# Reordering of the feed-forward work across TensorE, ScalarE and VectorE within one pipeline slot of a fused cross-attention and FFN kernel

A Trainium2 kernel in raw Bass, reviewed for correctness before it was run.

## The reference

~~~python
import numpy as np
import jax
import jax.numpy as jnp
def _softmax(x, axis=-1):
    return jax.nn.softmax(x, axis=axis)
def _gelu(x):
    return jax.nn.gelu(x, approximate=True)
def _silu(x):
    return jax.nn.silu(x)
def _sigmoid(x):
    return jax.nn.sigmoid(x)
def _layernorm(x, axis=-1, eps=1e-05):
    m = jnp.mean(x, axis=axis, keepdims=True)
    v = jnp.var(x, axis=axis, keepdims=True)
    return (x - m) / jnp.sqrt(v + eps)
def _scatter_add(tgt, idx, src, axis=0):
    return tgt.at[idx].add(src)
def _segment_sum(src, seg, n):
    return jax.ops.segment_sum(src, seg, n)
kernel_name = 'mk_xattn_ffn_d1_seqx_r2_6e580a'
def setup_inputs(seed: int=0):
    np.random.seed(seed)
    _w = jnp.asarray
    def _rec_inputs():
        import jax
        import jax.numpy as jnp
        _rk = jax.random.key(seed)
        x = -0.0002928 + 1 * jax.random.normal(jax.random.fold_in(_rk, 1), (4, 2048, 512), jnp.float32)
        _lenS = 2048 - jax.random.randint(jax.random.fold_in(_rk, 7), (4,), 0, max(1, 2048 // 4) + 1, jnp.int32)
        _lenS2 = 154 - jax.random.randint(jax.random.fold_in(_rk, 8), (4,), 0, max(1, 154 // 4) + 1, jnp.int32)
        _ctx_1024P = jax.random.normal(jax.random.fold_in(_rk, 11), (4, 16, 512), jnp.float32)
        _ctx_1024c = jax.random.dirichlet(jax.random.fold_in(_rk, 511), 0.3 * jnp.ones((16,), jnp.float32), (4, 154))
        _ctx_1024t = jnp.einsum('bsk,bkd->bsd', _ctx_1024c, _ctx_1024P)
        _ctx_1024t = _ctx_1024t * jax.lax.rsqrt(jnp.mean(jnp.square(_ctx_1024t)) + 1e-12) * 0.953939
        ctx_1024 = -1.39393e-06 + 0.999914 * (_ctx_1024t + 0.3 * jax.random.normal(jax.random.fold_in(_rk, 611), (4, 154, 512), jnp.float32))
        return (x, ctx_1024)
    x, ctx_1024 = _rec_inputs()
    def _L0_xattn_setup():
        import jax, jax.numpy as jnp
        import numpy as np
        import math
        D_MODEL = 512
        N_HEADS = 16
        key = jax.random.key(seed)
        ks = jax.random.split(key, 11)
        N, L, S = (2, 1024, 1024)
        d = D_MODEL
        s = 1.0 / math.sqrt(d)
        return {'queries': jax.random.normal(ks[0], (N, L, d), dtype=jnp.float32), 'keys': jax.random.normal(ks[1], (N, S, d), dtype=jnp.float32), 'values': jax.random.normal(ks[2], (N, S, d), dtype=jnp.float32), 'Wq': jax.random.normal(ks[3], (d, d), dtype=jnp.float32) * s, 'bq': jax.random.normal(ks[4], (d,), dtype=jnp.float32) * s, 'Wk': jax.random.normal(ks[5], (d, d), dtype=jnp.float32) * s, 'bk': jax.random.normal(ks[6], (d,), dtype=jnp.float32) * s, 'Wv': jax.random.normal(ks[7], (d, d), dtype=jnp.float32) * s, 'bv': jax.random.normal(ks[8], (d,), dtype=jnp.float32) * s, 'Wo': jax.random.normal(ks[9], (d, d), dtype=jnp.float32) * s, 'bo': jax.random.normal(ks[10], (d,), dtype=jnp.float32) * s}
    _L0_xattn_all = _L0_xattn_setup()
    _L0_xattn_in = {k: v for k, v in _L0_xattn_all.items() if k in ('Wq', 'bq', 'Wk', 'bk', 'Wv', 'bv', 'Wo', 'bo')}
    del _L0_xattn_all
    def _L0_ffn_setup():
        import jax, jax.numpy as jnp
        import numpy as np
        B, S, D_MODEL, D_HIDDEN = (4, 1024, 512, 2048)
        def act_quant(x):
            scale = 127.0 / jnp.clip(jnp.max(jnp.abs(x), axis=-1, keepdims=True), 1e-05)
            return jnp.clip(jnp.round(x * scale), -128, 127) / scale
        def weight_quant(w):
            scale = 1.0 / jnp.clip(jnp.mean(jnp.abs(w)), 1e-05)
            return jnp.clip(jnp.round(w * scale), -1, 1) / scale
        def bit_linear(x, w):
            xq = x + jax.lax.stop_gradient(act_quant(x) - x)
            wq = w + jax.lax.stop_gradient(weight_quant(w) - w)
            return jnp.einsum('bsd,hd->bsh', xq, wq)
        def depthwise_conv1d(x_bcl, w, b):
            y = jax.lax.conv_general_dilated(x_bcl, w, window_strides=(1,), padding=[(1, 1)], dimension_numbers=('NCH', 'OIH', 'NCH'), feature_group_count=x_bcl.shape[1])
            return y + b[None, :, None]
        key = jax.random.key(seed)
        ks = jax.random.split(key, 5)
        lim1 = 1.0 / np.sqrt(D_MODEL)
        lim2 = 1.0 / np.sqrt(D_HIDDEN)
        limc = 1.0 / np.sqrt(3.0)
        return {'x': jax.random.normal(ks[0], (B, S, D_MODEL), dtype=jnp.float32), 'w1': jax.random.uniform(ks[1], (D_HIDDEN, D_MODEL), jnp.float32, -lim1, lim1), 'conv_w': jax.random.uniform(ks[2], (D_HIDDEN, 1, 3), jnp.float32, -limc, limc), 'conv_b': jax.random.uniform(ks[3], (D_HIDDEN,), jnp.float32, -limc, limc), 'w2': jax.random.uniform(ks[4], (D_MODEL, D_HIDDEN), jnp.float32, -lim2, lim2)}
    _L0_ffn_all = _L0_ffn_setup()
    _L0_ffn_in = {k: v for k, v in _L0_ffn_all.items() if k in ('w1', 'conv_w', 'conv_b', 'w2')}
    del _L0_ffn_all
    return {'x': x, 'ctx_1024': ctx_1024, 'L0_xattn_Wq': _L0_xattn_in['Wq'], 'L0_xattn_bq': _L0_xattn_in['bq'], 'L0_xattn_Wk': _L0_xattn_in['Wk'], 'L0_xattn_bk': _L0_xattn_in['bk'], 'L0_xattn_Wv': _L0_xattn_in['Wv'], 'L0_xattn_bv': _L0_xattn_in['bv'], 'L0_xattn_Wo': _L0_xattn_in['Wo'], 'L0_xattn_bo': _L0_xattn_in['bo'], 'L0_ffn_w1': _L0_ffn_in['w1'], 'L0_ffn_conv_w': _L0_ffn_in['conv_w'], 'L0_ffn_conv_b': _L0_ffn_in['conv_b'], 'L0_ffn_w2': _L0_ffn_in['w2']}
def reference(x, ctx_1024, L0_xattn_Wq, L0_xattn_bq, L0_xattn_Wk, L0_xattn_bk, L0_xattn_Wv, L0_xattn_bv, L0_xattn_Wo, L0_xattn_bo, L0_ffn_w1, L0_ffn_conv_w, L0_ffn_conv_b, L0_ffn_w2):
    import jax
    import jax.numpy as jnp
    def _L0_xattn_ref(queries, keys, values, Wq, bq, Wk, bk, Wv, bv, Wo, bo):
        import jax, jax.numpy as jnp
        import numpy as np
        import math
        D_MODEL = 512
        N_HEADS = 16
        N, L, _ = queries.shape
        S = keys.shape[1]
        H = N_HEADS
        q = (queries @ Wq.T + bq).reshape(N, L, H, -1)
        k = (keys @ Wk.T + bk).reshape(N, S, H, -1)
        v = (values @ Wv.T + bv).reshape(N, S, H, -1)
        D = k.shape[-1]
        sm = jnp.einsum('nlhd,nshd->nlhs', q, k) / math.sqrt(D)
        causal_mask = jnp.triu(jnp.ones((L, S), dtype=bool), k=1)
        sm = jnp.where(causal_mask[None, :, None, :], -jnp.inf, sm)
        sm = jax.nn.softmax(sm, axis=-1)
        attn = jnp.einsum('nlhs,nshd->nlhd', sm, v)
        new_values = attn.reshape(N, L, H * D)
        return new_values @ Wo.T + bo
    def _L0_ffn_ref(x, w1, conv_w, conv_b, w2):
        import jax, jax.numpy as jnp
        import numpy as np
        B, S, D_MODEL, D_HIDDEN = (4, 1024, 512, 2048)
        def act_quant(x):
            scale = 127.0 / jnp.clip(jnp.max(jnp.abs(x), axis=-1, keepdims=True), 1e-05)
            return jnp.clip(jnp.round(x * scale), -128, 127) / scale
        def weight_quant(w):
            scale = 1.0 / jnp.clip(jnp.mean(jnp.abs(w)), 1e-05)
            return jnp.clip(jnp.round(w * scale), -1, 1) / scale
        def bit_linear(x, w):
            xq = x + jax.lax.stop_gradient(act_quant(x) - x)
            wq = w + jax.lax.stop_gradient(weight_quant(w) - w)
            return jnp.einsum('bsd,hd->bsh', xq, wq)
        def depthwise_conv1d(x_bcl, w, b):
            y = jax.lax.conv_general_dilated(x_bcl, w, window_strides=(1,), padding=[(1, 1)], dimension_numbers=('NCH', 'OIH', 'NCH'), feature_group_count=x_bcl.shape[1])
            return y + b[None, :, None]
        h = bit_linear(x, w1)
        h = depthwise_conv1d(h.transpose(0, 2, 1), conv_w, conv_b)
        h = h.transpose(0, 2, 1)
        h = jax.nn.silu(h)
        return bit_linear(h, w2)
    x = x + _L0_xattn_ref(_layernorm(x, axis=-1), ctx_1024, ctx_1024, L0_xattn_Wq, L0_xattn_bq, L0_xattn_Wk, L0_xattn_bk, L0_xattn_Wv, L0_xattn_bv, L0_xattn_Wo, L0_xattn_bo)
    x = x + _L0_ffn_ref(_layernorm(x, axis=-1), L0_ffn_w1, L0_ffn_conv_w, L0_ffn_conv_b, L0_ffn_w2)
    return x
_drawn_inputs = setup_inputs
def setup_inputs(seed=0):
    import zlib
    import numpy as np
    out = dict(_drawn_inputs(seed))
    spreads = {}
    factors = {'L0_xattn_bq': 6.479, 'L0_xattn_bk': 8.0}
    for name, (base, spread) in spreads.items():
        noise = np.random.default_rng([zlib.crc32(name.encode()), seed]).standard_normal(out[name].shape)
        drawn = base * np.exp(spread * noise) if base else spread * noise
        out[name] = jnp.asarray(drawn.astype(out[name].dtype))
    for name, factor in factors.items():
        out[name] = (out[name] * factor).astype(out[name].dtype)
    return out
~~~

## The kernel before

This version passed the check below.

Parts that the change does not touch are left out, as marked.

~~~python
from contextlib import ExitStack
import concourse.bass as bass
from concourse import mybir
ALU = mybir.AluOpType
ACT = mybir.ActivationFunctionType
AX = mybir.AxisListType
F32 = mybir.dt.float32
F16 = mybir.dt.float16
F8 = mybir.dt.float8e4
P = 128
HALF = 1536.0
ROUND = 1.5 * 2.0 ** 23
WS = 256.0
MASKED = -60000.0
EPS = 1e-5
QMAX = 127.0
def build(nc, x, ctx_in, Wq, bq, Wk, bk, Wv, bv, Wo, bo, w1, conv_w, conv_b, w2, out):
    NBATCH, L, D = x.shape
    S = ctx_in.shape[1]
    CH = w1.shape[0]
    HD = 32
    NG = D // P
    J = P // HD
    H = NG * J
    KT = D // P
    CT = CH // P
    TB = 512
    TT = TB // P
    BPB = L // TB
    NB = NBATCH * BPB
    S0, S1 = P, S - P
    SK = NBATCH * S
    SA = S0 + HD
    PAIR = 2 * S
    CG = CT // 4
    NS = NG * (J + 1)
# ... lines 37 to 39 left out
    kh_d = nc.dram_tensor("kh_scratch", (P, NG, SK), F16).ap()
    kl_d = nc.dram_tensor("kl_scratch", (P, NG, SK), F16).ap()
    v_d = nc.dram_tensor("v_scratch", (SK, D), F32).ap()
    def at(t, per, k):
        return t * per + k
    with ExitStack() as ctx:
        def sb(name, shape, dt):
            return ctx.enter_context(nc.sbuf_tensor(name, shape, dt))
        def sem(name):
            return ctx.enter_context(nc.semaphore(name))
# ... lines 50 to 107 left out
        ps = ctx.enter_context(nc.psum_tensor("ps", [P, 8, 512], F32))
        A = [ps[:, i, :] for i in range(6)]
        F = [ps[:, 6 + i, :] for i in range(2)]
# ... lines 111 to 136 left out
        V_AT = (0, 1, 2, 3, 0)
# ... lines 138 to 154 left out
        w_nat = sem("w_nat")
        w_tp = sem("w_tp")
        w_out = sem("w_out")
        w_cs = sem("w_cs")
        kb_in = sem("kb_in")
        kv_in = sem("kv_in")
        x_in = sem("x_in")
        ln1 = sem("ln1")
        pw1 = sem("pw1")
        xn_ok = sem("xn_ok")
        xt_ok = sem("xt_ok")
        xth = sem("xth")
        xtl = sem("xtl")
        q_ok = sem("q_ok")
        qh_ok = sem("qh_ok")
        ql_ok = sem("ql_ok")
        q_in = sem("q_in")
        sq_ok = sem("sq_ok")
        mx_ok = sem("mx_ok")
        mt_ok = sem("mt_ok")
        mtc = sem("mtc")
        m_in = sem("m_in")
        s_ok = sem("s_ok")
        e_ok = sem("e_ok")
        pv_ok = sem("pv_ok")
        o_ok = sem("o_ok")
        rz_ok = sem("rz_ok")
        rb_ok = sem("rb_ok")
        at_ok = sem("at_ok")
        ah_ok = sem("ah_ok")
        al_ok = sem("al_ok")
        op_ok = sem("op_ok")
        x2_ok = sem("x2_ok")
        ln2 = sem("ln2")
        pw2 = sem("pw2")
        xq_ok = sem("xq_ok")
        dgs_ok = sem("dgs_ok")
        xqt_ok = sem("xqt_ok")
        xqc = sem("xqc")
        sr_ok = sem("sr_ok")
        src = sem("src")
        edge = sem("edge")
        halo_ok = sem("halo_ok")
        h1_ok = sem("h1_ok")
        g_ok = sem("g_ok")
        c0_ok = sem("c0_ok")
        c1_ok = sem("c1_ok")
        c2_ok = sem("c2_ok")
        c2m_ok = sem("c2m_ok")
        c2p_ok = sem("c2p_ok")
        si_ok = sem("si_ok")
        pm_ok = sem("pm_ok")
        pmt_ok = sem("pmt_ok")
        fm = sem("fm")
        r2_ok = sem("r2_ok")
        r2c = sem("r2c")
        u_ok = sem("u_ok")
        v_ok = sem("v_ok")
        hq_ok = sem("hq_ok")
        y_ok = sem("y_ok")
        out_ok = sem("out_ok")
        stored = sem("stored")
        CONSTS = 17 + 3 + 2 + J + NG * (2 + J) + 1
        block = ctx.enter_context(nc.Block())
        SILUS = (range(0, 2), range(2, 4), range(4, 6), range(6, 8), range(8, 10), range(10, 12), range(12, CT))
        BY_DVE = (3, 5, 7, 11, 13, 15)
        TAP_POOL = (0, 1, 2, 3, 4, 5, 6, 8, 9, 10, 11, 12, 13)
        TAP_DVE = tuple(c for c in range(CT) if c not in TAP_POOL)
        BY_POOL = tuple(c for c in range(CT) if c not in BY_DVE)
        LASTU = 11
        def score_tiles(c):
            n = LASTU + 1
            return range(NS * c // n, NS * (c + 1) // n) if c < n else range(0)
        def slots(eng, slot):
            for s in range(-1, BPB - 1):
                slot(s, s % BPB, s // BPB)
            with eng.Fori(0, NBATCH - 1) as b:
                for j in range(BPB):
                    slot(b * BPB + (BPB - 1 + j), (BPB - 1 + j) % BPB, None, b)
            for s in range(NB - 1, NB + 2):
                slot(s, s % BPB, s // BPB)
        def s_is(s, n):
            return isinstance(s, int) and s == n
        def stages(s):
            if isinstance(s, int):
                return s + 1 < NB, 0 <= s < NB, 2 <= s
            return True, True, True
        @block.sync
        def _(sp):
            for i, W in enumerate((Wk, Wv, Wq, Wo)):
                sp.dma_start(wnat[:, i], W.rearrange("(i p) k -> p i k", p=P)).then_inc(w_ld[i], 16)
                if i == 0:
                    sp.dma_start(ctxm, ctx_in[:, 0:P, :].rearrange("b p d -> p b d")).then_inc(ctx_ld, 16)
                    sp.dma_start(ctxt, ctx_in[:, P:S, :].rearrange("b p d -> p b d")).then_inc(ctx_ld, 16)
            for i, b in enumerate((bq, bo, bk, bv)):
                sp.dma_start(osb[0:1, i, :], b.rearrange("(a d) -> a d", a=1)).then_inc(brow_in, 16)
            with nc.allow_non_contiguous_dma("conv weights, once"):
                sp.dma_start(cw[:], conv_w.rearrange("(c p) o k -> p c (o k)", p=P)).then_inc(small_in, 16)
                sp.dma_start(cb[:], conv_b.rearrange("(c p) -> p c", p=P)).then_inc(small_in, 16)
            sp.wait_ge(bias_ok, 3)
            low = pm[0:1, :, :].rearrange("p a t -> p (a t)").bitcast(F16).rearrange("p (a t) -> p a t", a=4)
            sp.dma_start(brow[1:2, :, :], low[:, 0:2]).then_inc(biaslo_in, 16)
            sp.dma_start(kvrow[1:2, :, :], low[:, 2:4]).then_inc(biaslo_in, 16)
            def load_x(t, ring):
                sp.dma_start(xr[:, ring], xf[bass.ds(t * TB, TB), :].rearrange("(i p) d -> p i d", p=P)
                             ).then_inc(x_in, 16)
            sp.wait_ge(su_tp, 2 * KT)
            load_x(0, 0)
            for k in range(NG):
                sp.wait_ge(su_kvl, 2 * (k + 1))
                kb = khl[:, (k % 2) * 2 * SK:(k % 2 + 1) * 2 * SK]
                sp.dma_start(kh_d[:, k, :], kb[:, 0:SK]).then_inc(k_out[k % 2], 16)
                sp.dma_start(kl_d[:, k, :], kb[:, SK:2 * SK]).then_inc(k_out[k % 2], 16)
                if k == 0:
                    sp.wait_ge(su_tp, 2 * KT + 4 * KT)
                c = slice(k * CG, (k + 1) * CG)
                sp.dma_start(w1nat[:, c], w1.rearrange("(c p) k -> p c k", p=P)[:, c]).then_inc(w_nat, 16)
            sp.wait_ge(su_kvh, 2 * NG + 1)
            for b in range(NBATCH):
                sp.dma_start(v_d[b * S + P:(b + 1) * S, :], vsb[b * HD:b * HD + S1, V_AT[0], :]).then_inc(v_out[0], 16)
            for b in range(NBATCH):
                sp.wait_ge(su_kvh, 2 * NG + 1 + b + 1)
                sp.dma_start(v_d[b * S:b * S + P, :], vsb[:, V_AT[b + 1], :]).then_inc(v_out[1], 16)
            for q in k_out + v_out:
                sp.wait_ge(q, 64)
            sp.wait_ge(const_ok, CONSTS)
            def fetch_kb(b):
                for j in range(J):
                    sp.dma_start(kB[j * HD:(j + 1) * HD, :, j * S:(j + 1) * S],
                                 kh_d[j * HD:(j + 1) * HD, :, bass.ds(b * S, S)]).then_inc(kb_in, 16)
            def fetch_kv(b):
                for j in range(J):
                    for part, src_d in enumerate((kh_d, kh_d, kl_d)):
                        sp.dma_start(kst[part * HD:(part + 1) * HD, j:H:J, 0:S],
                                     src_d[j * HD:(j + 1) * HD, :, bass.ds(b * S, S)]).then_inc(kv_in, 16)
                sp.dma_start(vm[:], v_d[bass.ds(b * S, P), :]).then_inc(kv_in, 16)
# ... lines 291 to 294 left out
            def slot(s, m, b_static, b=None):
                do_q, do_a, do_f = stages(s)
                nxt = None
                if m == BPB - 1 and do_q:
                    nxt = b + 1 if b is not None else b_static + 1
                if do_q:
                    if not isinstance(s, int) or s >= 3:
                        sp.wait_ge(stored, at(s, 16, -32))
# ... lines 303 to 310 left out
                if nxt is not None:
# ... lines 312 to 316 left out
                    fetch_kv(nxt)
                if do_q:
                    sp.wait_ge(qh_ok, at(s, NG, 2 * NG))
                    sp.wait_ge(ql_ok, at(s, NG, 2 * NG))
                    if do_a:
                        sp.wait_ge(s_ok, at(s, NS, NS))
                    for j in range(J):
                        for part, which in enumerate((0, 1, 0)):
                            sp.dma_start(qs[part * HD:(part + 1) * HD, j:H:J, :],
                                         qhl[j * HD:(j + 1) * HD, which, :, :]).then_inc(q_in, 16)
                    sp.wait_ge(mtc, at(s, 1, 2))
                    sp.dma_start(qs[3 * HD:3 * HD + 1, :, :], negmT[:]).then_inc(m_in, 16)
                if do_f:
                    sp.wait_ge(out_ok, at(s, 4, 4 * -1))
                    sp.dma_start(of[bass.ds((s - 2) * TB, TB), :].rearrange("(i p) d -> p i d", p=P),
# ... lines 332 to 343 left out
        def _(pool):
# ... lines 345 to 396 left out
            def slot(s, m, b_static, b=None):
                do_q, do_a, do_f = stages(s)
                for c in range(CT):
                    if do_q and c == 5:
                        pool.wait_ge(ln1, at(s, 7, 10))
                        gp.tensor_tensor(nw1[:, 1, :], nw1[:, 0, :], mhalf[:], ALU.pow).then_inc(pw1, 1)
                    if do_f and c in TAP_POOL:
                        pool.wait_ge(c1_ok, at(s, CT, c + 1 - 2 * CT))
                        n = len(TAP_POOL)
                        right = g[:, c % 4, 2:TB + 2]
                        gp.tensor_tensor(right, right, cw[:, c, 2:3].to_broadcast([P, TB]), ALU.mult).then_inc(c2m_ok, 1)
                        pool.wait_ge(c2m_ok, at(s, n, TAP_POOL.index(c) + 1 - 2 * n))
                        gp.tensor_tensor(h[:, c, :], h[:, c, :], right, ALU.add).then_inc(c2p_ok, 1)
                if do_a:
                    for k in range(NG):
                        pool.wait_ge(ah_ok, at(s, NG, k + 1))
                        gp.tensor_tensor(al(k), osb[:, k, :], ah(k), ALU.subtract).then_inc(al_ok, 1)
                if do_f:
                    pool.wait_ge(r2c, at(s, 1, -1))
                    for c in BY_POOL:
# ... lines 417 to 422 left out
        def _(pe):
            mm, tp = nc.tensor.matmul, nc.tensor.transpose
            pe.wait_ge(const_ok, CONSTS)
            def split_products(bank, terms, **kw):
                n = len(terms)
                for i, (a, b_) in enumerate(terms):
                    r = mm(bank, a, b_, start=i == 0, stop=i == n - 1, **kw)
# ... lines 430 to 511 left out
            def slot(s, m, b_static, b=None):
                do_q, do_a, do_f = stages(s)
                ffn_before = not isinstance(s, int) or s >= 3
                batch = None
# ... lines 516 to 565 left out
                def mm1_halo():
# ... lines 567 to 574 left out
                    r.then_inc(halo_ok, 1)
                def mm1(c):
                    if c == 1:
                        pe.wait_ge(edge, at(s, 5, 4 - 10))
# ... lines 579 to 613 left out
                def project_out(i, k):
# ... lines 615 to 619 left out
                    bank = A[4 + i % 2]
                    for a, part in ((0, ah), (0, al), (1, ah)):
                        mm(bank, part(k)[:, i * P:(i + 1) * P], WoT[:, a, k, :], start=k == 0 and a == 0 and part is ah, stop=False)
                    if k == KT - 1:
                        mm(bank, onesh[0:2, 0:P], brow[:, 1, :], start=False, stop=True).then_inc(op_ok, 1)
                def query_scores(i, k):
                    mq = (m + 1) % BPB
                    n = i * NG + k
                    if n == 0:
                        if m == BPB - 1:
                            pe.wait_ge(kb_in, at(b + 1 if b is not None else b_static + 1, 64, 64))
                        pe.wait_ge(qh_ok, at(s, NG, 2 * NG))
                        pe.wait_ge(ql_ok, at(s, NG, 2 * NG))
                    if n >= 2:
                        pe.wait_ge(mx_ok, at(s, 16, 16 + n - 1))
                    masked = mq == 0 and i < 2
                    for half in range(2):
                        bank = A[2 * (n % 2) + half][:, 0:PAIR]
                        r = mm(bank, qhl[:, 0, k, i * P:(i + 1) * P], kB[:, k, half * PAIR:(half + 1) * PAIR],
                               start=True, stop=not masked)
                        if masked:
                            r = mm(bank, identh[:], maskq[:, i].rearrange("p a s -> p (a s)"), start=False, stop=True)
                    r.then_inc(sq_ok, 1)
                def turn_maxima():
                    pe.wait_ge(mx_ok, at(s, 16, 32))
                    bank = halves(A[0], TB)
                    for i in range(TT):
                        r = tp(bank[0:H, i * P:(i + 1) * P], negm[:, i, :], identh[:])
                    r.then_inc(mt_ok, 1)
                def turn_xq():
                    for k in range(KT):
                        if k == 0:
                            pe.wait_ge(xq_ok, at(s, TT, TT))
                            if do_q:
                                pe.wait_ge(mx_ok, at(s, 16, 32))
                        bank = halves(A[2 + k], TB)
                        for i in range(TT):
                            r = tp(bank[:, i * P:(i + 1) * P], hlq(i)[:, k * P:(k + 1) * P], identh[:])
                        r.then_inc(xqt_ok, 1)
                    pe.wait_ge(dgs_ok, at(s, 1, 1))
                    for i in range(TT):
                        r = mm(A[1][:, i * P:(i + 1) * P], onesf[:], dgs[:, i, :], start=True, stop=True)
                    r.then_inc(sr_ok, 1)
                def turn_pm():
                    pe.wait_ge(pm_ok, at(s, 2, 2 - 4))
                    for i in range(TT):
                        for k in range(2):
                            r = tp(F[i // 2][:, (2 * (i % 2) + k) * P:(2 * (i % 2) + k + 1) * P], pm[:, k, i * P:(i + 1) * P], identf[:])
                    r.then_inc(pmt_ok, 1)
                def spread_scales():
                    pe.wait_ge(fm, at(s, 6, 6 - 12))
                    for i in range(TT):
                        r = mm(F[0][:, i * P:(i + 1) * P], onesf[:], dgr[:, i, :], start=True, stop=True)
                    r.then_inc(r2_ok, 1)
                def mm2(i, tiles=range(CT)):
                    bank = F[(i + 1) % 2]
                    if tiles[0] == 0:
                        if i == 0:
                            pe.wait_ge(hq_ok, at(s, CT, -CT))
                        if i >= 2:
                            pe.wait_ge(out_ok, at(s, 4, i - 1 - 8))
                        mm(bank, negh[0:1, :], csum2[:], start=True, stop=False)
                    for c in tiles:
                        r = mm(bank, hq(c)[:, i * P:(i + 1) * P], w2T[:, c, :], start=False, stop=c == CT - 1)
                    if tiles[-1] == CT - 1:
                        r.then_inc(y_ok, 1)
                for c in range(CT):
                    if do_f:
                        mm1(c)
                        if c == 0:
                            mm1_halo()
                    if do_a:
                        for i in score_tiles(c):
                            score(i)
                            if i >= 2:
                                pv(i - 2)
                        if c == LASTU + 1:
                            for i in range(NS - 2, NS):
                                pv(i)
                    if s_is(s, 0) and c == 8:
                        pe.wait_ge(w_step, 9)
                        w_sums(1)
                    if s_is(s, 1):
                        w_turn(1, c)
                        if c == CT - 1:
                            w_colsums(1)
                    if do_q and c == LASTU + 1:
                        turn_x(range(KT))
                    if s_is(s, -1):
                        if c == LASTU + 2:
                            for k in range(CT):
                                w_turn(0, k)
                            w_colsums(0)
                for k in range(NG):
                    if do_q:
                        project_q(k)
                    if do_a and k < 2:
                        spread_sums(2 * k)
                        spread_sums(2 * k + 1)
                for i in range(2):
                    if do_a:
                        for k in range(KT):
                            project_out(i, k)
                    if do_f:
                        if i == 0:
                            turn_pm()
                        else:
                            spread_scales()
                for i in range(TT):
                    for k in range(NG):
                        if do_q:
                            query_scores(i, k)
                        if do_a and i < 2:
                            project_out(i + 2, k)
                        if do_f and i >= 2:
                            mm2(0, range(2 * (NG * (i - 2) + k), 2 * (NG * (i - 2) + k) + 2))
                if do_q:
                    turn_maxima()
                if do_f:
                    mm2(1)
                    mm2(2)
                if do_a:
                    turn_xq()
                if do_f:
                    mm2(3)
            slot(-1, BPB - 1, -1)
            slot(0, 0, 0)
            slot(1, 1, 0)
            pe.wait_ge(w_step, 18)
            slot(2, 2, 0)
            with pe.Fori(0, NBATCH - 1) as b:
                for j in range(BPB):
                    slot(b * BPB + (BPB - 1 + j), (BPB - 1 + j) % BPB, None, b)
            for s in range(NB - 1, NB + 2):
                slot(s, s % BPB, s // BPB)
        @block.scalar
        def _(act):
# ... lines 757 to 789 left out
            def slot(s, m, b_static, b=None):
                do_q, do_a, do_f = stages(s)
                def exp(i):
                    act.wait_ge(s_ok, at(s, NS, i + 1))
# ... lines 794 to 804 left out
                def tap0(c):
# ... lines 806 to 809 left out
                        else:
                            act.wait_ge(y_ok, at(s, TT, -2 * TT))
                    nc.scalar.activation(h[:, c, :], g[:, c % 4, 0:TB], ACT.Identity, bias=cb[:, c:c + 1],
                                         scale=cw[:, c, 0:1]).then_inc(c0_ok, 1)
                def silu(c):
                    if c in TAP_POOL:
                        n = len(TAP_POOL)
                        act.wait_ge(c2p_ok, at(s, n, TAP_POOL.index(c) + 1 - 2 * n))
                    else:
                        n = len(TAP_DVE)
                        act.wait_ge(c2_ok, at(s, n, TAP_DVE.index(c) + 1 - 2 * n))
                    nc.scalar.activation(h[:, c, :], h[:, c, :], ACT.Silu).then_inc(si_ok, 1)
                def r2_copy():
                    act.wait_ge(r2_ok, at(s, 1, -1))
                    copy(r2[:], F[0]).then_inc(r2c, 1)
                def rounded(c):
                    if c in BY_DVE:
                        n = len(BY_DVE)
                        act.wait_ge(v_ok, at(s, n, BY_DVE.index(c) + 1 - 2 * n))
                    else:
                        n = len(BY_POOL)
                        act.wait_ge(u_ok, at(s, n, BY_POOL.index(c) + 1 - 2 * n))
                    copy(hq(c), h[:, c, :], bias=HALF).then_inc(hq_ok, 1)
                def normalise1():
                    act.wait_ge(ln1, at(s, 7, 14))
                    if do_a:
                        act.wait_ge(xt_ok, at(s, KT, KT))
                    else:
                        for q in k_out:
                            act.wait_ge(q, 64)
                    for i in range(TT):
                        nc.scalar.activation(xn[:, i, :], xr[:, (m + 1) % 4, i, :], ACT.Identity, bias=nb1[:, i:i + 1],
                                             scale=nw1[:, 2, i:i + 1]).then_inc(xn_ok, 1)
                def x_high(k):
                    act.wait_ge(xt_ok, at(s, KT, KT + k + 1))
                    if k == 0 and do_a:
                        act.wait_ge(q_ok, at(s, NG, NG))
                    copy(hl[:, 0, k, :], A[k]).then_inc(xth, 1)
                def q_high(k):
                    act.wait_ge(q_ok, at(s, NG, NG + k + 1))
                    if k == 0 and do_a:
                        act.wait_ge(q_in, at(s, 192, 192))
                    copy(qhl[:, 0, k, :], A[k], scale=1.0 / WS).then_inc(qh_ok, 1)
                def at_high(k):
                    act.wait_ge(at_ok, at(s, NG, k + 1))
                    copy(ah(k), osb[:, k, :]).then_inc(ah_ok, 1)
                for c in range(CT + 1):
                    if do_a:
                        for i in score_tiles(c):
                            exp(i)
                            if i % (J + 1) == 3 and i > J:
                                o_copy(i // (J + 1) - 1)
                    if do_f and c >= 1:
                        tap0(c - 1)
                    if do_q and c == 9:
                        normalise1()
                    if do_a and c == LASTU + 1:
                        o_copy(NG - 1)
                    if do_q and c == 13:
                        for k in range(KT):
                            x_high(k)
                    if do_f and c > LASTU:
                        for k in SILUS[c - LASTU - 1]:
                            silu(k)
                for part in range(2):
                    if do_a:
                        at_high(2 * part)
                        at_high(2 * part + 1)
                    if do_f:
                        for k in SILUS[CT - LASTU + part]:
                            silu(k)
                if do_q:
                    for k in range(NG):
                        q_high(k)
                if do_f:
                    r2_copy()
                    for c in range(CT):
                        rounded(c)
                if do_q:
                    act.wait_ge(mt_ok, at(s, 1, 2))
                    if do_a:
                        act.wait_ge(m_in, at(s, 16, 16))
                    copy(negmT[:], halves(A[0], TB)[0:H, :]).then_inc(mtc, 1)
                if do_a:
                    act.wait_ge(ln2, at(s, 11, 11))
                    for i in range(TT):
                        nc.scalar.activation(hlq(i), osb[:, i, :], ACT.Copy, bias=HALF, scale=qm1[:, 3, i:i + 1]).then_inc(xq_ok, 1)
                    for k in range(KT):
                        act.wait_ge(xqt_ok, at(s, KT, k + 1))
                        copy(xqT[:, m % 2, k, :], halves(A[2 + k], TB)).then_inc(xqc, 1)
                    act.wait_ge(sr_ok, at(s, 1, 1))
                    copy(srow[:, m % 2, :], A[1]).then_inc(src, 1)
            slots(act, slot)
        @block.vector
        def _(dve):
            ve = nc.vector
            dve.wait_ge(const_ok, CONSTS)
            dve.wait_ge(brow_in, 64)
            bl = pm[0:1, :, :].rearrange("p a t -> p (a t)").bitcast(F16).rearrange("p (a t) -> p a t", a=4)
            ve.tensor_scalar(osb[0:1, :, :], osb[0:1, :, :], WS, None, ALU.mult).then_inc(bias_ok, 1)
            dve.wait_ge(bias_ok, 1)
            for a, row in ((0, brow), (2, kvrow)):
                r = ve.tensor_copy(row[0:1, :, :], osb[0:1, a:a + 2, :])
            r.then_inc(bias_ok, 1)
            dve.wait_ge(bias_ok, 2)
            for a, row in ((0, brow), (2, kvrow)):
                r = ve.tensor_tensor(bl[:, a:a + 2], osb[0:1, a:a + 2, :], row[0:1, :, :], ALU.subtract)
            r.then_inc(bias_ok, 1)
            n = 0
            for k in range(KT):
                for half in range(2):
                    dve.wait_ge(su_hi, n + 1)
                    o = slice(half * PAIR, (half + 1) * PAIR)
                    ve.tensor_tensor(ctxT[:, 1, k, o], A[n % 2][:, 0:PAIR], ctxT[:, 0, k, o], ALU.subtract).then_inc(su_lo, 1)
                    n += 1
            for WT in (WkT, WvT, WqT, WoT):
                for k in range(KT):
                    dve.wait_ge(su_hi, n + 1)
                    ve.scalar_tensor_tensor(out=WT[:, 1, k, :], in0=A[n % 2][:, :], scalar=WS, in1=WT[:, 0, k, :],
                                            op0=ALU.mult, op1=ALU.subtract).then_inc(su_lo, 1)
                    n += 1
            n = 0
            for k in range(NG):
                for half in range(2):
                    dve.wait_ge(su_kvh, n + 1)
                    o = (k % 2) * 2 * SK + half * PAIR
                    ve.scalar_tensor_tensor(out=khl[:, o + SK:o + SK + PAIR], in0=A[2 + n % 2][:, 0:PAIR],
                                            scalar=HD ** -0.5 / WS, in1=khl[:, o:o + PAIR],
                                            op0=ALU.mult, op1=ALU.subtract).then_inc(su_kvl, 1)
                    n += 1
            def w_mean(w):
                dve.wait_ge(w_nat, 64 * (w + 1))
                ve.tensor_reduce(gh[:, :, 0], stage.rearrange("p (c k) -> p c k", k=D), AX.X, ALU.add,
                                 apply_absolute_value=True).then_inc(w_step, 1)
                dve.wait_ge(w_step, 9 * w + 1)
# ... lines 945 to 984 left out
            def slot(s, m, b_static, b=None):
                do_q, do_a, do_f = stages(s)
                mf = m % 2
                mt = (m + 2) % BPB
# ... lines 989 to 1032 left out
                def dequant(c):
                    dve.wait_ge(h1_ok, at(s, CT, c + 1 - 2 * CT))
                    if c - 4 in TAP_POOL:
                        n = len(TAP_POOL)
                        dve.wait_ge(c2p_ok, at(s, n, TAP_POOL.index(c - 4) + 1 - 2 * n))
                    elif c >= 4:
                        n = len(TAP_DVE)
                        dve.wait_ge(c2_ok, at(s, n, TAP_DVE.index(c - 4) + 1 - 2 * n))
                    ve.scalar_tensor_tensor(out=g[:, c % 4, 1:TB + 1], in0=F[(c + 1) % 2], scalar=bias1[:, c:c + 1],
# ... lines 1042 to 1097 left out
                def maximum(i, k):
# ... lines 1099 to 1103 left out
                    ve.tensor_reduce(negm[:, i, k * J:(k + 1) * J].rearrange("p (b e) -> p b e", b=2), banks,
                                     AX.X, ALU.max, negate=True).then_inc(mx_ok, 1)
                def scaled(c):
                    dve.wait_ge(r2c, at(s, 1, -1))
                    ve.tensor_tensor(h[:, c, :], h[:, c, :], r2[:], ALU.mult).then_inc(v_ok, 1)
# ... lines 1109 to 1129 left out
                    ve.reciprocal(qm1[:, 2, :], qm1[:, 1, :])
                    ve.tensor_scalar(qm1[:, 0, :], qm1[:, 1, :], mw[:, 0, 3:4], None, ALU.mult).then_inc(ln2, 1)
                    dve.wait_ge(ln2, at(s, 11, 10))
                    ve.tensor_scalar(qm1[:, 3, :], qm1[:, 2, :], QMAX, None, ALU.mult).then_inc(ln2, 1)
                    dve.wait_ge(ln2, at(s, 11, 11))
                    if not (isinstance(s, int) and s == 0):
                        dve.wait_ge(sr_ok, at(s, 1, 0))
                    for i in range(TT):
                        r = ve.tensor_scalar(dgs[:, i, :], identf[:], qm1[:, 0, i:i + 1], None, ALU.mult)
                    r.then_inc(dgs_ok, 1)
                def result(i):
                    dve.wait_ge(y_ok, at(s, TT, i + 1 - 2 * TT))
                    ve.scalar_tensor_tensor(out=xr[:, (m + 2) % 4, i, :], in0=F[(i + 1) % 2], scalar=s2[:, i:i + 1],
                                            in1=xr[:, (m + 2) % 4, i, :], op0=ALU.mult, op1=ALU.add).then_inc(out_ok, 1)
                if do_f:
                    edges()
                for c in range(CT + 2):
                    if s_is(s, -1) and c == 9:
                        w_mean(0)
                        w_quant(0)
                    if s_is(s, -1) and c == 15:
                        for k in range(CT):
                            w_copy(0, k)
                        w_bias(0)
                    if s_is(s, 0) and c == 0:
                        w_mean(1)
                    if s_is(s, 0) and c == 9:
                        w_quant(1)
                    if s_is(s, 1) and 2 <= c:
                        w_copy(1, c - 2)
                        if c == CT + 1:
                            w_bias(1)
                    if do_f:
                        if c < CT:
                            dequant(c)
                        if c >= 2:
                            taps(c - 2)
                    if do_q and 2 <= c < 2 + TT:
                        norm1_part(c - 2)
                    if do_q and c == 6:
                        norm1_stats()
                    if do_q and c == 8:
                        norm1()
                    if do_q and c in (13, 14):
                        x_low(2 * (c - 13))
                        x_low(2 * (c - 13) + 1)
                    if do_a and c == 15:
                        reciprocal()
                for part in range(2):
                    if do_a:
                        attention(2 * part)
                        attention(2 * part + 1)
                    if do_f:
                        absmax(part)
                if do_q:
                    q_low(0)
                    q_low(1)
                if do_f:
                    scales2()
                if do_q:
                    q_low(2)
                    q_low(3)
                if do_a:
                    residual(0)
                if do_f:
                    for c in BY_DVE:
                        scaled(c)
                for i in range(TT):
                    if do_q:
                        for k in range(NG):
                            maximum(i, k)
                    if do_a and i < TT - 1:
                        residual(i + 1)
                        if i == TT - 2:
                            norm2()
                if do_f:
                    result(0)
                if do_a:
                    quantise()
                if do_f:
                    for i in range(1, TT):
                        result(i)
            slot(-1, BPB - 1, -1)
            slot(0, 0, 0)
            slot(1, 1, 0)
            slot(2, 2, 0)
            with dve.Fori(0, NBATCH - 1) as b:
                for j in range(BPB):
                    slot(b * BPB + (BPB - 1 + j), (BPB - 1 + j) % BPB, None, b)
            for s in range(NB - 1, NB + 2):
                slot(s, s % BPB, s // BPB)
_INS = ["x", "ctx_1024", "L0_xattn_Wq", "L0_xattn_bq", "L0_xattn_Wk", "L0_xattn_bk", "L0_xattn_Wv", "L0_xattn_bv",
        "L0_xattn_Wo", "L0_xattn_bo", "L0_ffn_w1", "L0_ffn_conv_w", "L0_ffn_conv_b", "L0_ffn_w2"]
def kernel(**inputs):
    import numpy as np
    import concourse.bacc as bacc
    from concourse.bass_utils import run_bass_kernel_spmd
    nc = bacc.Bacc("TRN2", target_bir_lowering=False, num_devices=1)
    arrays, args = {}, []
    for name in _INS:
        a = np.ascontiguousarray(inputs[name])
        arrays[f"in_{name}"] = a
        args.append(nc.dram_tensor(f"in_{name}", a.shape, mybir.dt.from_np(a.dtype), kind="ExternalInput").ap())
    out = nc.dram_tensor("out", inputs["x"].shape, F32, kind="ExternalOutput").ap()
    build(nc, *args, out)
    r = run_bass_kernel_spmd(nc, [arrays], core_ids=[0])
    return r.results[0]["out"]
~~~

## The change

The change moves work within a slot so that engines wait less on each other. TensorE issues the first FFN product of channel tile 13 directly behind that of tile 12, ahead of the last attention products and the transposes of x. ScalarE finishes all remaining SiLU tiles before the second pair of attention splits. VectorE spreads its six rescalings of the hidden activations between the score maxima, one after every second maximum, so that TensorE gets its score banks back sooner.

~~~diff
--- before.py
+++ after.py
@@ -215,9 +215,9 @@
         out_ok = sem("out_ok")
         stored = sem("stored")
         CONSTS = 17 + 3 + 2 + J + NG * (2 + J) + 1
         block = ctx.enter_context(nc.Block())
-        SILUS = (range(0, 2), range(2, 4), range(4, 6), range(6, 8), range(8, 10), range(10, 12), range(12, CT))
+        SILUS = (range(0, 2), range(2, 4), range(4, 6), range(6, 8), range(8, 10), range(10, CT))
         BY_DVE = (3, 5, 7, 11, 13, 15)
         TAP_POOL = (0, 1, 2, 3, 4, 5, 6, 8, 9, 10, 11, 12, 13)
         TAP_DVE = tuple(c for c in range(CT) if c not in TAP_POOL)
         BY_POOL = tuple(c for c in range(CT) if c not in BY_DVE)
@@ -683,12 +683,14 @@
                         r = mm(bank, hq(c)[:, i * P:(i + 1) * P], w2T[:, c, :], start=False, stop=c == CT - 1)
                     if tiles[-1] == CT - 1:
                         r.then_inc(y_ok, 1)
                 for c in range(CT):
-                    if do_f:
+                    if do_f and c != LASTU + 2:
                         mm1(c)
                         if c == 0:
                             mm1_halo()
+                        if c == LASTU + 1:
+                            mm1(c + 1)
                     if do_a:
                         for i in score_tiles(c):
                             score(i)
                             if i >= 2:
@@ -870,15 +872,17 @@
                             x_high(k)
                     if do_f and c > LASTU:
                         for k in SILUS[c - LASTU - 1]:
                             silu(k)
-                for part in range(2):
-                    if do_a:
-                        at_high(2 * part)
-                        at_high(2 * part + 1)
-                    if do_f:
-                        for k in SILUS[CT - LASTU + part]:
-                            silu(k)
+                if do_a:
+                    at_high(0)
+                    at_high(1)
+                if do_f:
+                    for k in SILUS[CT - LASTU]:
+                        silu(k)
+                if do_a:
+                    at_high(2)
+                    at_high(3)
                 if do_q:
                     for k in range(NG):
                         q_high(k)
                 if do_f:
@@ -1190,15 +1194,14 @@
                     q_low(2)
                     q_low(3)
                 if do_a:
                     residual(0)
-                if do_f:
-                    for c in BY_DVE:
-                        scaled(c)
                 for i in range(TT):
-                    if do_q:
-                        for k in range(NG):
+                    for k in range(NG):
+                        if do_q:
                             maximum(i, k)
+                        if do_f and k % 2 and 2 * i + k // 2 < len(BY_DVE):
+                            scaled(BY_DVE[2 * i + k // 2])
                     if do_a and i < TT - 1:
                         residual(i + 1)
                         if i == TT - 2:
                             norm2()
~~~

## The check

The check is the build for the chip, then a run in the instruction-level simulator with its race detector on. The run must end, and the outputs must be finite and agree with the reference within bounds. The ways it can end:

A. it passes
B. a data race: two accesses to the same memory (SBUF, PSUM or DRAM) that nothing orders, a PSUM bank conflict among them
C. a semaphore race: a wait that different increments can meet, or an increment or clear that is not ordered with a wait and can change what the wait sees
D. deadlock or hang: instructions wait on each other for ever, whether the build finds the cycle, the simulator stops, or the run times out
E. NaN or inf turns up in an output or on the way
F. wrong values: finite, but they differ from the reference by more than the check allows
G. a read of memory that was never written or still holds another tile's data, or an access out of bounds
H. the build refuses the kernel: no space, an operand or instruction that the hardware rules do not allow, or a check of the builder such as low-precision accumulation
I. the chip stops the program with an error

## The review, before the run

The slots with s = -1, 0 and 1 have `do_f` false, so each changed loop reduces to its old order there. The first slot that can behave differently is s = 2, where `do_q`, `do_a` and `do_f` all hold.

**SiLU groups.** ScalarE uses `SILUS[0..4]` for c = 12..16 and then `SILUS[CT - LASTU]` = `SILUS[5]` = range(10, 16). All 16 tiles run once and in order, so the counts on `si_ok` keep their meaning. silu(12..15) need `c2p_ok` and `c2_ok`, which GpSimd and VectorE produce in their channel loops, before `attention` and the `al` splits. Delaying at_high(2) and at_high(3) closes no cycle. `r2_copy` still follows every SiLU. Safe.

**mm1(13) moved up.** `h1_ok` is still incremented in channel order. The product goes to F[0], last read by dequant(11). That dequant needs `h1_ok` for tile 11 and taps(7), and VectorE reaches it after taps(8), which needs tap0(8). ScalarE issues tap0(8) at c = 9, well before o_copy(3), the copy that needs pv(19). No cycle. The buffer wait inside mm1 is not shown, but the channel order it depends on is unchanged. Safe.

**Order of scaled.** For odd k the index is 2i + k//2, which gives 0,1 / 2,3 / 4,5 for i = 0, 1, 2, and i = 3 is cut off. All six `v_ok` increments occur in `BY_DVE` order, so the counts are right. `r2c` comes from ScalarE's `r2_copy`, ahead of `rounded`, and that copy waits for spread_scales, which TensorE issues before the score loop, so the first scaled calls can run.

**Position of scaled against TensorE.** This place deserves the least trust. In the score loop TensorE issues `query_scores(i, k)` and then, for i >= 2, two tiles of `mm2(0, ...)`. The first such call, at (2,0), executes `pe.wait_ge(hq_ok, at(s, CT, -CT))`. At s = 2 that is 16, which is every `rounded` tile of the slot.

- ScalarE runs `rounded` in channel order. For c = 13 it waits on `v_ok` for `at(s, n, BY_DVE.index(c) + 1 - 2 * n)` = 12 + 5 - 12 = 5, the fifth scaled call.
- VectorE issues that fifth call, `scaled(BY_DVE[4])`, at i = 2, k = 1, after `maximum(2, 1)`. Before the change all six stood in front of the loop.
- `maximum(2, 1)` reduces the banks that `query_scores(2, 1)` fills. Its wait line is not shown, but `sq_ok` is incremented once per (i, k), so it must wait for the tenth increment of the slot.
- TensorE issues `query_scores(2, 1)` only after the mm2 call at (2,0).

With numbers at s = 2: `sq_ok` has 48 from slots -1, 0 and 1, plus 9 for n = 0..8, so 57, and VectorE needs 58. `v_ok` is at 4 and ScalarE needs 5. `hq_ok` is at 13 (tiles 0..12) and TensorE needs 16. TensorE waits on ScalarE, ScalarE on VectorE, and VectorE on TensorE.

No other engine breaks the ring. GpSimd supplies only the `BY_POOL` tiles, and ScalarE's in-order queue stops at tile 13. The Trainium skill's "Debugging Trainium Hangs" page lists an unsatisfiable set of semaphore waits as a kernel-level cause of hangs, and this is one.

The ring needs `do_q` and `do_f` together, so the drain slots NB-1 and later would not show it, but execution stops at s = 2.

**Earlier failures.** No operand, shape, dtype or allocation changes, so the build has nothing new to refuse. The rescaling arithmetic is the same, and nothing wrong is written before the stop. In slot 2 the moved accesses keep their semaphore waits, so a race report ahead of the hang is unlikely.

Chances: A 3%, B 2%, C 1%, D 91%, E 0.5%, F 1%, G 0.5%, H 0.5%, I 0.5%.

Forecast: D

## The result

The version deadlocked.

~~~text
DeadlockException: Deadlock detected!
simulate(): machine quiescent with 56 timeline(s) still parked — deadlock:
  core 0 I-10700: parked on SemWait { wait: SyncWait { sync_type: semaphore, id: 139, ant_name: Some("sq_ok"), wait_mode: sem_ge_imm, wait_value: Some(58), wait_reg: None }, receive_overhead_ns: 7 }
  core 0 I-10702: parked on DeviceAcquire { device: Engine { engine: DVE, component: WAIT_STAGE }, role: OTHER, parts: DeviceParts { mask: 65535, mode: 0 } }
  core 0 I-10704: parked on DeviceAcquire { device: Engine { engine: DVE, component: WAIT_STAGE }, role: OTHER, parts: DeviceParts { mask: 65535, mode: 0 } }
  core 0 I-10706: parked on DeviceAcquire { device: Engine { engine: DVE, component: WAIT_STAGE }, role: OTHER, parts: DeviceParts { mask: 65535, mode: 0 } }
  core 0 I-10708: parked on DeviceAcquire { device: Engine { engine: DVE, component: WAIT_STAGE }, role: OTHER, parts: DeviceParts { mask: 65535, mode: 0 } }
  core 0 I-10710: parked on DeviceAcquire { device: Engine { engine: DVE, component: WAIT_STAGE }, role: OTHER, parts: DeviceParts { mask: 65535, mode: 0 } }
  core 0 I-10712: parked on DeviceAcquire { device: Engine { engine: DVE, component: WAIT_STAGE }, role: OTHER, parts: DeviceParts { mask: 65535, mode: 0 } }
  core 0 I-10714: parked on DeviceAcquire { device: Engine { engine: DVE, component: WAIT_STAGE }, role: OTHER, parts: DeviceParts { mask: 65535, mode: 0 } }
  core 0 I-10715: parked on DeviceAcquire { device: Engine { engine: DVE, component: WAIT_STAGE }, role: OTHER, parts: DeviceParts { mask: 65535, mode: 0 } }
  core 0 I-10720: parked on DeviceAcquire { device: Engine { engine: DVE, component: ISSUE_QUEUE }, role: OTHER, parts: DeviceParts { mask: 65535, mode: 0 } }
  core 0 I-200: parked on SemWait { wait: SyncWait { sync_type: semaphore, id: 142, ant_name: Some("mtc"), wait_mode: sem_ge_imm, wait_value: Some(4), wait_reg: None }, receive_overhead_ns: 0 }
  core 0 I-3396: parked on DeviceAcquire { device: Engine { engine: PE, component: WAIT_STAGE }, role: OTHER, parts: DeviceParts { mask: 65535, mode: 0 } }
  core 0 I-3396: parked on SemWait { wait: SyncWait { sync_type: semaphore, id: 180, ant_name: Some("hq_ok"), wait_mode: sem_ge_imm, wait_value: Some(16), wait_reg: None }, receive_overhead_ns: 29 }
  core 0 I-3397: parked on DeviceAcquire { device: Engine { engine: PE, component: WAIT_STAGE }, role: OTHER, parts: DeviceParts { mask: 65535, mode: 0 } }
  core 0 I-3398: parked on DeviceAcquire { device: Engine { engine: PE, component: WAI
~~~

## The repair

A later version passed the same check. Against the failing version:

~~~diff
--- before.py
+++ after.py
@@ -1193,20 +1193,20 @@
                 if do_q:
                     q_low(2)
                     q_low(3)
                 if do_a:
                     residual(0)
                 for i in range(TT):
                     for k in range(NG):
                         if do_q:
                             maximum(i, k)
-                        if do_f and k % 2 and 2 * i + k // 2 < len(BY_DVE):
-                            scaled(BY_DVE[2 * i + k // 2])
+                        if do_f and i < 2 and k:
+                            scaled(BY_DVE[3 * i + k - 1])
                     if do_a and i < TT - 1:
                         residual(i + 1)
                         if i == TT - 2:
                             norm2()
                 if do_f:
                     result(0)
                 if do_a:
                     quantise()
                 if do_f:
~~~

## Why

The fault is the new place of `scaled` on VectorE:

`if do_f and k % 2 and 2 * i + k // 2 < len(BY_DVE):`
`scaled(BY_DVE[2 * i + k // 2])`

Before the change all six calls stood in front of the `for i in range(TT)` loop. Now calls 1 to 4 fall at (i, k) = (0,1), (0,3), (1,1), (1,3). Calls 5 and 6 fall at (2,1) and (2,3).

The code order on each engine in slot s = 2, the first with `do_f`, is as follows.

- **TensorE.** Each trip issues `query_scores(i, k)`. For i >= 2 it then issues `mm2(0, ...)`. The first of these, at (2,0), holds `pe.wait_ge(hq_ok, at(s, CT, -CT))`, which is 2·16 − 16 = 16. `query_scores(2, 1)` comes after that wait.
- **ScalarE.** `rounded(c)` runs in channel order. For c = 13 it waits for `v_ok` of 12 + 4 + 1 − 12 = 5, the fifth `scaled`. Tiles 13 to 15 and their `hq_ok` increments come after that wait.
- **VectorE.** `maximum(2, 1)` comes before the fifth `scaled`. It reduces the scores that `query_scores(2, 1)` writes.

`sq_ok` rises once per `query_scores`, so 16 per slot. Slots −1, 0 and 1 give 48, and n = i·NG + k = 9 for (2,1), so `maximum(2, 1)` needs 58. TensorE has issued n = 0 to 8, so the count stops at 57.

TensorE therefore waits for ScalarE, ScalarE for VectorE and VectorE for TensorE. The tool shows two sides with these values: `sq_ok` with `Some(58)`, with instructions queued behind on the DVE wait stage, and `hq_ok` with `Some(16)` on PE. The `mtc` wait for 4 belongs to SyncE: at(2, 1, 2) = 4, and ScalarE makes that increment only after its `rounded` loop. It is a consequence, not part of the ring.

The repair changes only the placement:

`if do_f and i < 2 and k:`
`scaled(BY_DVE[3 * i + k - 1])`

The indices are now 0, 1, 2 at i = 0 and 3, 4, 5 at i = 1, so each tile still runs once and in `BY_DVE` order. The last call stands behind `maximum(1, 3)`, which needs `sq_ok` of 48 + 8 = 56. TensorE issues that product before its first `hq_ok` wait. VectorE can finish all six rescalings without anything that lies behind the wait, ScalarE can reach `hq_ok` of 16, and the ring is gone. This is a cure: no wait was weakened or removed.

The split of `if do_q` inside the k loop, the new `SILUS`, the order of `at_high` and the earlier `mm1(c + 1)` stay in the repaired version, which passed. They did not cause the deadlock.

The printed list breaks off, so it does not show ScalarE's own wait. The `v_ok` value of 5, and `hq_ok` standing at 13 when everything stops, are derived from the code.

## On a chip

The fault would do harm on a chip: the three engines would wait on semaphores that never reach their values, and the run would be expected to end in a timeout (not run). This rests on the code's waits and on the Trainium skill's "Debugging Trainium Hangs" page, which lists an unsatisfiable set of dependencies or semaphore waits as a cause of hangs.

## The review in hindsight

The review was right. The deciding step was to place the fifth `scaled` call at i = 2, k = 1 and compare that with the first `mm2` call at (2,0): "VectorE issues that fifth call, `scaled(BY_DVE[4])`, at i = 2, k = 1, after `maximum(2, 1)`."

It worked out 58 for `sq_ok` and 16 for `hq_ok`, and the tool printed both. It also said openly that the wait line of `maximum` is left out and derived its value from the one `sq_ok` increment per (i, k). The message confirms that inference.

Its clearance of the SiLU grouping and of the earlier `mm1` agrees with the repaired version, which keeps both and passes. No real flaw shows.

## What to carry to other kernels

When work is moved into a loop on one engine, find the trip on which each moved increment now falls, and compare it with the trip on which another engine first waits, directly or through a third engine, for work that needs that increment. If a wait inside the same loop lies between them, follow it back to its producer and check that the producer is issued before its own engine blocks. Matching totals and an unchanged order of increments do not exclude a ring: here all six `v_ok` increments were present and in order, and the last two stood too late.
